# A change to a kernel

A Trainium2 kernel in raw Bass. Each change is traced through the code before it is run; then its result is given, and at the end why.

## The inputs

From the reference program:

~~~python
kernel_name = 'mk_conv_attn_hybrid_d2_conv_nhwc256_r4_748602'
~~~

The reference program's inputs, by name, type and shape:

~~~text
x: float32 [8, 16, 16, 64]
L0_conv_om_kernel: float32 [3, 3, 64, 27]
L0_conv_om_bias: float32 [27]
L0_conv_kernel: float32 [576, 64]
L0_conv_bias: float32 [1, 1, 1, 64]
L1_attn_ln_gamma: float32 [64]
L1_attn_ln_beta: float32 [64]
L1_attn_f_in_proj_w: float32 [256, 64]
L1_attn_f_conv_w: float32 [128, 1, 4]
L1_attn_f_conv_b: float32 [128]
L1_attn_f_x_proj_w: float32 [48, 128]
L1_attn_f_dt_proj_w: float32 [128, 16]
L1_attn_f_dt_proj_b: float32 [128]
L1_attn_f_A_log: float32 [128, 16]
L1_attn_f_D: float32 [128]
L1_attn_f_out_proj_w: float32 [64, 128]
L1_attn_b_in_proj_w: float32 [256, 64]
L1_attn_b_conv_w: float32 [128, 1, 4]
L1_attn_b_conv_b: float32 [128]
L1_attn_b_x_proj_w: float32 [48, 128]
L1_attn_b_dt_proj_w: float32 [128, 16]
L1_attn_b_dt_proj_b: float32 [128]
L1_attn_b_A_log: float32 [128, 16]
L1_attn_b_D: float32 [128]
L1_attn_b_out_proj_w: float32 [64, 128]
L1_ffn_W_gat: float32 [64, 16]
L1_ffn_att_src: float32 [4, 4]
L1_ffn_att_dst: float32 [4, 4]
L1_ffn_b_gat: float32 [16]
L1_ffn_ln_gamma: float32 [16]
L1_ffn_ln_beta: float32 [16]
L1_ffn_W1: float32 [4, 64, 128]
L1_ffn_b1: float32 [4, 128]
L1_ffn_W2: float32 [4, 128, 64]
L1_ffn_b2: float32 [4, 64]
L1_ffn_edge_index: int32 [2, 262144]
~~~

## The kernel

This version passes the check below. Parts that the changes do not touch are left out, as marked.

~~~python
from contextlib import ExitStack
import concourse.bass as bass
from concourse import mybir
P = 128
BATCH, HEIGHT, WIDTH, C = 8, 16, 16, 64
SEQ = HEIGHT * WIDTH
T = BATCH * SEQ
NT = T // P
K2 = 9
OM = 3 * K2
DI, DS, DTR, TAPS = 128, 16, 16, 4
SEQP = SEQ + 2 * (TAPS - 1)
HALF = T // 2
EDGES = 262144
EPP = EDGES // P
LAST = T - 1
HI, LO = 32, 64
HCH = 296
CHUNKS = [(e, min(HCH, EPP - e)) for e in range(0, EPP, HCH)]
CAP = 56
W = 56
ROUNDS = CAP // 8
OMQ = 4
TPQ = NT // OMQ
POOL_TAPS = 5
NPO = T // P
W_AT = (0, 10, 26, 44, W)
WCH = len(W_AT) - 1
WC_MAX = max(b - a for a, b in zip(W_AT, W_AT[1:]))
DVE_NODES = 11
HEADS, EXP = 4, 4
HE = HEADS * EXP
ROW = HE + HEADS
HID = 2 * C
LW = 32
BIG = 1.0e30
LEFT_COLUMN = 8 + (P // LW) * 33
LEFT_ROUND = 4 + 8 * LEFT_COLUMN
# ... lines 39 to 41 left out
ALU = mybir.AluOpType
ACT = mybir.ActivationFunctionType
AX = mybir.AxisListType.X
class Link:
    def __init__(self, eng, sem):
        self.eng, self.sem, self.n = eng, sem, 0
    def __call__(self, ins):
        self.go(ins)
        self.wait()
    def go(self, ins):
        self.n += 1
        ins.then_inc(self.sem, 1)
    def wait(self):
        self.eng.wait_ge(self.sem, self.n)
def program(nc, a, out):
    with ExitStack() as ctx:
        def sb(name, shape, dt=F32):
            return ctx.enter_context(nc.sbuf_tensor(name, shape, dt))
        def sem(name):
            return ctx.enter_context(nc.semaphore(name))
        ps = ctx.enter_context(nc.psum_tensor("ps", [P, 8, 512], F32))
        def banks(lo, n, parts=P):
            return ps[0:parts, lo:lo + n, :].rearrange("p b n -> p (b n)")
        class Arena:
            def __init__(self, name, words):
                self.mem, self.words, self.top = sb(name, [P, words]), words, 0
            def __call__(self, n, dt=F32, parts=P):
                lo, words = self.top, n if dt != BF16 else (n + 1) // 2
                self.top += words
                assert self.top <= self.words, self.top
                v = self.mem[0:parts, lo:lo + words]
                return v if dt == F32 else v.bitcast(dt)
        ident = sb("ident", [P, P])
        ones_f = sb("ones_f", [1, P])
# ... lines 76 to 84 left out
        tri = sb("tri", [P, P], BF16)
        sel = sb("sel", [96, 32], BF16)
        iota_j = sb("iota_j", [P, NPO])
        tiebreak = sb("tiebreak", [P, EXP, EXP])
        w_om2 = sb("w_om2", [P, 3, OM])
        w_om1 = sb("w_om1", [C, 3, OM])
        b_om = sb("b_om", [OM, 1])
        w_cv = sb("w_cv", [C, K2, C])
        b_cv = sb("b_cv", [1, C])
# ... lines 94 to 123 left out
        hi_b = sb("hi_b", [P, EPP], BF16)
        lo_b = sb("lo_b", [P, EPP], BF16)
# ... lines 126 to 136 left out
        src_idx = sb("src_idx", [P, W], I32)
        jslot = sb("jslot", [P, 2, W])
        pen = sb("pen", [P, NPO, W])
        hist_s = sb("hist_s", [P, LO])
        cnt4 = sb("cnt4", [P, 4, NPO])
        cnt = sb("cnt", [P, NPO])
        nleft = sb("nleft", [P, 2])
        nleft_i = sb("nleft_i", [1, 2], I32)
# ... lines 145 to 166 left out
        ar = Arena("arena", 26800)
        one_hi = ar(HI * HCH, BF16).rearrange("p (v e) -> p v e", v=HI)
        one_lo = ar(LO * HCH, BF16).rearrange("p (v e) -> p v e", v=LO)
        s_buf = [ar(K2 * SEQ).rearrange("p (k y x) -> p k y x", k=K2, x=WIDTH)]
        s_t = [ar(2 * K2 * P).rearrange("p (n q) -> p n q", n=2 * K2) for _ in range(2)]
        xk = [ar(2 * K2 * C).rearrange("p (t n) -> p t n", t=2) for _ in range(2)]
        wy = ar(NT * K2 * HEIGHT).rearrange("p (t k y) -> p t k y", t=NT, k=K2)
        ar.top = 0
        src_i = ar(EPP, I32)
        dst_i = ar(EPP, I32)
        e_tmp = ar(EPP)
        e_tm2 = ar(EPP)
        e_int = ar(EPP, I32)
        cw_b = [ar(TAPS * DI).rearrange("p (k c) -> p k c", k=TAPS) for _ in range(2)]
        x_dup = ar(NT * 2 * C).rearrange("p (t r c) -> p t r c", t=NT, r=2)
        om_t = s_t[1].rearrange("p n q -> p (n q)")[0:OM, 0:T]
        ar.top = 0
# ... lines 184 to 194 left out
        ar.top = loop_at
# ... lines 196 to 198 left out
        ar.top = x0_at
        ar.top = x1_at
# ... lines 201 to 204 left out
        ar.top = 0
# ... lines 206 to 208 left out
        ar.top = x0_at + 2 * T
# ... lines 210 to 215 left out
        ar.top = x1_at
# ... lines 217 to 219 left out
        def chunk_products(wc):
            return prod[:, 0:HE * NPO * wc].rearrange("p (h x j w) -> p h x j w", h=HEADS, x=EXP, j=NPO)
        def chunk_weights(wc):
            return e_c[:, 0:HEADS * NPO * wc].rearrange("p (h j w) -> p h j w", h=HEADS, j=NPO)
        ar.top = x1_at + T
        prod = ar(HE * NPO * WC_MAX)
        ar.top = x1_at + 2 * T
# ... lines 227 to 238 left out
        s_rows = [b.rearrange("p k y x -> p k (y x)") for b in s_buf]
# ... lines 240 to 249 left out
        t2 = br(NPO * C).rearrange("p (j c) -> p j c", j=NPO)
        res_d = nc.dram_tensor("res_scratch", [T, C], F32).ap()
        tab_d = nc.dram_tensor("node_rows", [T, ROW], F32).ap()
        cnt_d = nc.dram_tensor("hist_scratch", [4, T], F32).ap()
        left_d = nc.dram_tensor("left_scratch", [1, P * (ROW + 1)], F32).ap()
        names = """x_in edge_in wconv_in gb_in wmamba_in cw_in wffn_in att_in pool_step xdup_in ident_ready const_ready dve_step act_step
            xt_ready stats_ready pair_ready var_ready std_ready gn_ready xhat_ready xhat2_ready xc_ready
            omt_psum omt_ready om_ready om_read off_ready abs_step wx_ready
            hat_ready s_ready s2_ready st_psum st_ready xk_psum xk_ready conv_out t1_ready
            onehot_ready onehot_used hist_ready hist_out hist_back
            ln_var ln_std res_ready res_out res_back xn_ready xn2_ready xnt_psum xnt_ready taps_ready
            xs_psum xs_ready z_psum z_ready dbc_psum hi_ready rest_ready mid_ready bc_ready dt_psum
            dtw_psum dtw_ready sp_relu sp_abs sp_exp sp_ln dt_ready uu_ready nega_ready diag_ready
# ... lines 263 to 269 left out
        PRE = ("f_", "b_")
        edge_v = a["edges"].rearrange("r (p e) -> r p e", p=P)
        @block.sync
        def _(sp):
# ... lines 274 to 281 left out
            sp.dma_start(w_cv[:], a["kernel"].rearrange("(k c) n -> c k n", c=C)).then_inc(s["wconv_in"], 16)
            sp.dma_start(b_cv[:], a["bias"]).then_inc(s["wconv_in"], 16)
            sp.dma_start(src_i, edge_v[0]).then_inc(s["edge_in"], 16)
            sp.dma_start(dst_i, edge_v[1]).then_inc(s["edge_in"], 16)
# ... lines 286 to 312 left out
            sp.wait_ge(s["xn_ready"], NT // TPQ)
            sp.dma_start(resb, res_d.rearrange("(p j) c -> p j c", p=P)).then_inc(s["res_back"], 16)
            sp.wait_ge(s["hist_ready"], 1)
            sp.dma_start(cnt_d.rearrange("g (h l) -> (g h) l", l=LO), hist_s[:]).then_inc(s["hist_out"], 16)
            sp.wait_ge(s["hist_out"], 16)
            sp.dma_start(cnt4[:], cnt_d.rearrange("g (p j) -> p g j", p=P)).then_inc(s["hist_back"], 16)
            sp.wait_ge(s["h_ready"], 1)
            sp.dma_start(tab_d.rearrange("(p j) r -> p j r", p=P), hrow[:]).then_inc(s["tab_out"], 16)
            sp.wait_ge(s["tab_out"], 16)
# ... lines 322 to 329 left out
        def _(g):
# ... lines 331 to 348 left out
            k(g.iota(iota_x[:], pattern=[[0, 3], [1, 3], [-1, WIDTH]], base=-1, channel_multiplier=0,
                     allow_small_or_imprecise_dtypes=True))
            k(g.iota(iota_n[:], pattern=[[1, P]], base=0, channel_multiplier=0, allow_small_or_imprecise_dtypes=True))
            k(g.iota(iota_j[:], pattern=[[1, NPO]], base=0, channel_multiplier=0, allow_small_or_imprecise_dtypes=True))
            k(g.memset(tri[:], 1.0))
            k(g.affine_select(out=tri[:], in_=tri[:], compare_op=ALU.is_gt, fill=0.0, base=0,
                              pattern=[[1, P]], channel_multiplier=-1))
# ... lines 356 to 360 left out
            g.affine_select(out=tiebreak[:], in_=tiebreak[:], compare_op=ALU.is_gt, fill=0.0, base=0,
                            pattern=[[1, EXP], [-1, EXP]], channel_multiplier=0).then_inc(s["const_ready"], 1)
            for i in range(NT):
                if i % TPQ == 0:
                    g.wait_ge(s["wx_ready"], i // TPQ + 1)
                if i >= 2:
                    g.wait_ge(s["st_psum"], 3 * i - 3)
                kk = slice(K2 - POOL_TAPS, K2)
                g.tensor_tensor(s_buf[i % 2][:, kk], wy[:, i, kk].unsqueeze(3).to_broadcast([P, POOL_TAPS, HEIGHT, WIDTH]),
# ... lines 370 to 419 left out
        def _(pe):
# ... lines 421 to 427 left out
            pe.wait_ge(s["stats_ready"], 1)
            pe.matmul(ps[:, 4, 0:2 * BATCH], pairmat[:], ms[:].rearrange("p b s -> p (b s)"), start=True, stop=True).then_inc(s["pair_ready"], 1)
            pe.wait_ge(s["wconv_in"], 96)
            def om_chunk(q):
                pe.wait_ge(s["xhat_ready"], 2 * q + 2)
                pe.wait_ge(s["xhat2_ready"], 2 * q + 2)
                if q >= 2:
                    pe.wait_ge(s["omt_ready"], q - 1)
                o = ps[0:OM, (4, 7)[q % 2], :]
                for ky in range(3):
                    pe.matmul(o, w_om2[:, ky, :], xpad[:, 2 * q:2 * q + 2, ky:ky + HEIGHT, 0:WIDTH], start=(ky == 0), stop=False)
                for ky in range(3):
                    m = pe.matmul(o, w_om1[:, ky, :], xpad[0:C, 2 * q:2 * q + 2, ky:ky + HEIGHT, 2:2 + WIDTH], start=False, stop=(ky == 2))
                m.then_inc(s["omt_psum"], 1)
            def om_turn(q):
                pe.wait_ge(s["omt_ready"], q + 1)
                if q >= 2:
                    pe.wait_ge(s["om_read"], q - 1)
                for i in range(TPQ):
                    m = pe.transpose(ps[:, 5 + q % 2, OM * i:OM * i + OM], om_t[:, P * (TPQ * q + i):P * (TPQ * q + i) + P], ident[0:OM, 0:OM])
                m.then_inc(s["om_ready"], 1)
            def xk_part(n):
                b, tau, hf = n // 4, (n // 2) % 2, n % 2
                if n >= 1:
                    pe.wait_ge(s["xk_ready"], n)
                pe.matmul(ps[:, 7, 0:288], xc[:, b, P * tau:P * tau + P],
                          w_cv[:].rearrange("p k n -> p (k n)")[:, 288 * hf:288 * hf + 288], start=True, stop=True).then_inc(s["xk_psum"], 1)
            def conv_tail(i):
                b = i // 2
                pe.wait_ge(s["st_ready"], 3 * i + 3)
                pe.wait_ge(s["xk_ready"], 4 * b + 4)
                if i >= 2:
                    pe.wait_ge(s["t1_ready"], i - 1)
                else:
                    pe.wait_ge(s["om_read"], OMQ)
                o = ps[:, 5 + i % 2, 0:C]
                pe.matmul(o, ones_f[:], b_cv[:], start=True, stop=False)
                for t in range(K2):
                    for tau in range(2):
                        m = pe.matmul(o, s_t[i % 2][:, 2 * t + tau, :], xk[b % 2][:, tau, C * t:C * t + C],
                                      start=False, stop=(t == K2 - 1 and tau == 1))
                m.then_inc(s["conv_out"], 1)
            def hist_chunk(ch):
                pe.wait_ge(s["onehot_ready"], ch + 1)
                for e in range(0, CHUNKS[ch][1], 4):
                    for q in range(4):
                        m = pe.matmul(ps[32 * q:32 * q + 32, 4, 0:LO], one_hi[:, :, e + q], one_lo[:, :, e + q],
                                      start=(ch == 0 and e == 0), stop=(ch == len(CHUNKS) - 1 and e == CHUNKS[ch][1] - 4),
                                      tile_position=(0, 32 * q))
                m.then_inc(s["onehot_used"], 1)
            om_chunk(0)
            om_chunk(1)
# ... lines 480 to 488 left out
            for i in range(NT):
                pe.wait_ge(s["s_ready"], i + 1)
                pe.wait_ge(s["s2_ready"], i + 1)
                for q in range(3):
                    n = 3 * i + q
                    if n >= 2:
                        pe.wait_ge(s["st_ready"], n - 1)
                    for v in range(6):
                        t = 6 * q + v
                        m = pe.transpose(ps[:, 2 * (n % 2) + v // 4, (v % 4) * P:(v % 4) * P + P],
                                         s_rows[i % 2][:, t // 2, (t % 2) * P:(t % 2) * P + P], ident[:])
                    m.then_inc(s["st_psum"], 1)
                if i < NT - 2:
                    xk_part(4 + 2 * i)
                if i:
                    conv_tail(i - 1)
                if i < NT - 2:
                    xk_part(5 + 2 * i)
                if i % 2 == 0 and 1 <= i // 2 < len(CHUNKS):
                    hist_chunk(i // 2 - 1)
            conv_tail(NT - 1)
            pe.wait_ge(s["own_ready"], 1)
            pe.wait_ge(s["t1_ready"], NT - 1)
            for c in range(CAP):
                m = pe.matmul(ps[:, 5, 0:P], tri[:], own1[:, c, :], start=(c == 0), stop=(c == CAP - 1))
# ... lines 514 to 524 left out
            for d in range(2):
                pe.matmul(ps[:, 7, DI * d:DI * d + DI], xd_w[d][:], dp_w[d][:], start=True, stop=True).then_inc(s["dtw_psum"], 1)
            def project_x(d):
                for hf in range(2):
                    if d:
                        pe.wait_ge(s["rest_ready"], hf + 1)
                    for q in (2 * hf, 2 * hf + 1):
                        for j in range(TAPS // 2):
                            shift = 2 * j if d == 0 else TAPS + 1 - 2 * j
                            m = pe.matmul(ps[:, q, :], w_tap[d][:, j, :], xnt[:, 2 * q:2 * q + 2, shift:shift + SEQ],
                                          start=(j == 0), stop=(j == TAPS // 2 - 1))
                    m.then_inc(s["xs_psum"], 1)
            def project_z(d):
                for hf in range(2):
                    if d:
                        pe.wait_ge(s["sp_abs"], 2 + hf + 1)
                        pe.wait_ge(s["sp_relu"], 2 + hf + 1)
                    for q in (2 * hf, 2 * hf + 1):
                        m = pe.matmul(ps[:, 4 + q, :], in_w[d][0:C, DI:2 * DI], xnt[0:C, 2 * q:2 * q + 2, TAPS - 1:TAPS - 1 + SEQ],
                                      start=True, stop=True)
                    m.then_inc(s["z_psum"], 1)
# ... lines 546 to 578 left out
            def rows(d, hf, i0, n, e):
                pe.wait_ge(s["scan_ready"], n + 1)
                for q in range(2):
                    m = pe.matmul(ps[:, 6 * e + q, :], sel[:, i0].to_broadcast([96, P]),
                                  bc3[d][0:96, hf * HALF + 512 * q:hf * HALF + 512 * q + 512], start=True, stop=True)
                m.then_inc(s["b_psum"], 1)
            def rows_c(d, hf, i0, n):
                pe.wait_ge(s["c_ready"], n + 1)
                for q in range(2):
                    m = pe.matmul(ps[:, 2 + q, :], sel[:, i0].to_broadcast([96, P]),
                                  bc3[d][0:96, hf * HALF + 512 * q:hf * HALF + 512 * q + 512], start=True, stop=True)
                m.then_inc(s["c_psum"], 1)
            def add_state(n, e):
                pe.wait_ge(s["g_ready"], n + 3)
                for q in range(2):
                    m = pe.matmul(ps[:, 4 + q, :], ident[:], gg[e][:, 512 * q:512 * q + 512], start=False, stop=True, skip_group_check=True)
                m.then_inc(s["g_used"], 1)
            def first_rows(blk):
                d, hf = blk // 2, blk % 2
                pe.wait_ge(s["bc_ready"], d + 1)
                for e in range(2):
                    rows(d, hf, slice(e, e + 1), 16 * blk + e, e)
                    rows_c(d, hf, slice(DS + e, DS + e + 1), 16 * blk + e)
# ... lines 602 to 677 left out
        def _(act):
# ... lines 679 to 684 left out
            for b in range(BATCH):
                f(xpad[C:P, b, 1:1 + HEIGHT, 0:WIDTH], ps[C:P, b // 2, (b % 2) * SEQ:(b % 2) * SEQ + SEQ].rearrange("p (y x) -> p y x", x=WIDTH),
                  ACT.Identity, scale=gnv[C:P, 1, b:b + 1], bias=gnv[C:P, 2, b:b + 1]).then_inc(s["xhat2_ready"], 1)
            act.wait_ge(s["xhat_ready"], BATCH)
            f(xc.rearrange("p b (y x) -> p b y x", x=WIDTH), xpad[0:C, :, 1:1 + HEIGHT, 1:1 + WIDTH], ACT.Copy).then_inc(s["xc_ready"], 1)
            def om_copy(q):
                act.wait_ge(s["omt_psum"], q + 1)
                f(om_t[:, 512 * q:512 * q + 512], ps[0:OM, (4, 7)[q % 2], :], ACT.Identity, bias=b_om[:]).then_inc(s["omt_ready"], 1)
            def hats(q):
                ii = slice(TPQ * q, TPQ * q + TPQ)
                act.wait_ge(s["off_ready"], q + 1)
                f(wx[:, ii], wx[:, ii], ACT.Abs, bias=pl[:]).then_inc(s["abs_step"], 1)
                f(wy[:, ii], wy[:, ii], ACT.Abs, bias=ph[:]).then_inc(s["abs_step"], 1)
                act.wait_ge(s["abs_step"], 2 * q + 1)
                f(wx[:, ii], wx[:, ii], ACT.Relu, scale=-1.0, bias=1.0)
                act.wait_ge(s["abs_step"], 2 * q + 2)
                f(wy[:, ii], wy[:, ii], ACT.Relu, scale=-1.0, bias=1.0)
                f(msk[:, ii], om[:, ii, 2 * K2:OM], ACT.Sigmoid).then_inc(s["hat_ready"], 1)
            om_copy(0)
            om_copy(1)
            hats(0)
            om_copy(2)
            om_copy(3)
            def xk_copy(n):
                b, tau, hf = n // 4, (n // 2) % 2, n % 2
                act.wait_ge(s["xk_psum"], n + 1)
                if b >= 2:
                    act.wait_ge(s["conv_out"], 2 * b - 2)
                f(xk[b % 2][:, tau, 288 * hf:288 * hf + 288], ps[:, 7, 0:288], ACT.Copy).then_inc(s["xk_ready"], 1)
            def ln_root(n):
                sl = slice(TPQ * (n // 2), TPQ * (n // 2) + TPQ)
                act.wait_ge(s["ln_var"], n + 1)
                f(lns[:, 4, sl], lns[:, 3, sl], ACT.Sqrt).then_inc(s["ln_std"], 1)
            for n in range(4):
                xk_copy(n)
            for i in range(NT):
                if i >= 2:
                    act.wait_ge(s["conv_out"], i - 1)
                for q in range(3):
                    n = 3 * i + q
                    act.wait_ge(s["st_psum"], n + 1)
                    f(s_t[i % 2][:, 6 * q:6 * q + 6, :].rearrange("p n q -> p (n q)"), banks(2 * (n % 2), 2)[:, 0:6 * P], ACT.Copy).then_inc(s["st_ready"], 1)
                if i < NT - 2:
                    xk_copy(4 + 2 * i)
                    xk_copy(5 + 2 * i)
                if 1 <= i < OMQ:
                    hats(i)
                if i >= 6 and i % TPQ in (2, 3):
# ... lines 733 to 736 left out
            for part in range(2):
                sl = slice(0, NT - TPQ) if part == 0 else slice(NT - TPQ, NT)
                act.wait_ge(s["xn_ready"], 3 + part)
                f(xn2[:, sl, 0, :], x_tok[:, sl], ACT.Copy)
                f(xn2[:, sl, 1, :], x_tok[:, sl], ACT.Copy).then_inc(s["xn2_ready"], 1)
# ... lines 742 to 745 left out
            for part in range(2):
                act.wait_ge(s["xnt_psum"], part + 1)
                bb = slice(0, 6) if part == 0 else slice(6, 8)
                for r in range(2):
                    rr = slice(C * r, C * r + C)
                    f(xnt[rr, bb, TAPS - 1 - r:TAPS - 1 - r + SEQ], ps[rr, 3 * part:3 + part, :].rearrange("p b n -> p (b n)").rearrange("p (b s) -> p b s", s=SEQ),
                      ACT.Identity, scale=gb[rr, 0:1], bias=gb[rr, 1:2]).then_inc(s["xnt_ready"], 1)
            act.wait_ge(s["wmamba_in"], 2 * 8 * 16)
            for d in range(2):
# ... lines 755 to 759 left out
            def silu_z(d):
                for hf in range(2):
                    act.wait_ge(s["z_psum"], 2 * d + hf + 1)
                    f(zs[d][:, cols[hf]], banks(4 + 2 * hf, 2), ACT.Silu).then_inc(s["z_ready"], 1)
# ... lines 764 to 814 left out
            def hidden(n):
                q, e = n // EXP, n % EXP
                act.wait_ge(s["hid_psum"], n + 1)
                if n >= 2:
                    act.wait_ge(s["eo_psum"], n - 1)
                f(hid[n % 2], ps[:, 6 + n % 2, :], ACT.Gelu, bias=b1[:, e:e + 1]).then_inc(s["hid_ready"], 1)
                if e == 0 and q:
                    act.wait_ge(s["eo_psum"], 4 * q)
                    f(eo[:, 4 * q - 4:4 * q].rearrange("p j e c -> p (j e c)"), banks(4 * ((q - 1) % 2), 2), ACT.Copy).then_inc(s["eo_read"], 1)
# ... lines 824 to 850 left out
        def _(v):
            k = Link(v, s["dve_step"])
            def bc(ap, axis, n):
                shape = list(ap.unsqueeze(axis).shape)
                shape[axis] = n
                return ap.unsqueeze(axis).to_broadcast(shape)
# ... lines 857 to 896 left out
            for d in range(2):
                ts(diag_d[d][:], ident[:], vec[d][:, 2:3], None, ALU.mult).then_inc(s["diag_ready"], 1)
            v.wait_ge(s["edge_in"], 32)
            k.go(v.tensor_copy(e_tmp, src_i))
# ... lines 901 to 903 left out
            def read_om(q):
                v.wait_ge(s["om_ready"], q + 1)
                v.tensor_copy(om[:, TPQ * q:TPQ * q + TPQ].rearrange("p t n -> p (t n)"), ps[:, 5 + q % 2, 0:TPQ * OM]).then_inc(s["om_read"], 1)
            def offsets(q):
                ii = slice(TPQ * q, TPQ * q + TPQ)
                for i2 in range(2):
                    jj = slice(TPQ * q + i2, TPQ * q + TPQ, 2)
                    k.go(tt(wy[:, jj], bc(om[:, jj, 0:2 * K2:2], 3, HEIGHT),
                            bc(iota_y[:, i2, :].rearrange("p (k y) -> p k y", k=K2), 1, TPQ // 2), ALU.add))
                tt(wx[:, ii], bc(om[:, ii, 1:2 * K2:2], 3, WIDTH), bc(iota_x[:], 1, TPQ), ALU.add).then_inc(s["off_ready"], 1)
            def masks(q):
                ii = slice(TPQ * q, TPQ * q + TPQ)
                v.wait_ge(s["hat_ready"], q + 1)
                k(ts(msk[:, ii], msk[:, ii], 2.0, None, ALU.mult))
                tt(wx[:, ii], wx[:, ii], bc(msk[:, ii], 3, WIDTH), ALU.mult).then_inc(s["wx_ready"], 1)
            read_om(0)
            v.wait_ge(s["om_read"], 1)
            offsets(0)
            k(ts(e_tmp, e_tmp, float(LAST), None, ALU.is_lt))
            k.go(stt(out=lo_b[:], in0=e_tmp, scalar=float(LO), in1=e_int, op0=ALU.mult, op1=ALU.add))
            k(stt(out=e_tm2, in0=e_tm2, scalar=float(T), in1=e_tmp, op0=ALU.is_lt, op1=ALU.mult))
            k(stt(out=keys[:, 0:EPP], in0=keys[:, 0:EPP], scalar=1.0, in1=e_tm2, op0=ALU.add, op1=ALU.mult))
            k(ts(e_int, dst_i, 6, None, ALU.arith_shift_right))
            k.go(v.tensor_copy(hi_b[:], e_int))
            read_om(1)
            def conv_sum(i):
                v.wait_ge(s["conv_out"], i + 1)
                tt(x_tok[:, i, :], x_tok[:, i, :], ps[:, 5 + i % 2, 0:C], ALU.add).then_inc(s["t1_ready"], 1)
            def norm(dst, src, diff, sq, st, n, width, out_sem):
                k(v.tensor_reduce(out=st[:, 0, :], in_=src, axis=AX, op=ALU.add))
# ... lines 934 to 945 left out
            def center(sl, src):
                k(v.tensor_reduce(out=lns[:, 0, sl], in_=src, axis=AX, op=ALU.add))
                k(ts(lns[:, 1, sl], lns[:, 0, sl], 1.0 / C, None, ALU.mult))
                k(tt(lnd, src, bc(lns[:, 1, sl], 2, C), ALU.subtract))
                k(tt(lsq, lnd, lnd, ALU.mult))
                k(v.tensor_reduce(out=lns[:, 2, sl], in_=lsq, axis=AX, op=ALU.add))
                ts(lns[:, 3, sl], lns[:, 2, sl], 1.0 / C, 1e-5, ALU.mult, ALU.add).then_inc(s["ln_var"], 1)
            def ln_first(g):
                sl = slice(TPQ * g, TPQ * g + TPQ)
                center(sl, x_tok[:, sl])
            def ln_second(g):
                sl = slice(TPQ * g, TPQ * g + TPQ)
                v.wait_ge(s["ln_std"], 2 * g + 1)
                k(v.reciprocal(lns[:, 5, sl], lns[:, 4, sl]))
                k(tt(un, lnd, bc(lns[:, 5, sl], 2, C), ALU.mult))
                tt(x_tok[:, sl], x_tok[:, sl], un, ALU.add).then_inc(s["res_ready"], 1)
                center(sl, un)
            def ln_end(g):
                sl = slice(TPQ * g, TPQ * g + TPQ)
                v.wait_ge(s["ln_std"], 2 * g + 2)
                k(v.reciprocal(lns[:, 5, sl], lns[:, 4, sl]))
                v.wait_ge(s["res_out"], 16 * g + 16)
                tt(x_tok[:, sl], lnd, bc(lns[:, 5, sl], 2, C), ALU.mult).then_inc(s["xn_ready"], 1)
            def onehots(ch, part):
                e0, en = CHUNKS[ch]
                if ch and part == 0:
                    v.wait_ge(s["onehot_used"], ch)
                for x in range(part * (HI + LO) // 2, (part + 1) * (HI + LO) // 2):
                    if x < HI:
                        m = ts(one_hi[:, x, 0:en], hi_b[:, e0:e0 + en], float(x), None, ALU.is_equal)
                    else:
                        m = ts(one_lo[:, x - HI, 0:en], lo_b[:, e0:e0 + en], float(x - HI), None, ALU.is_equal)
                    if x < HI + LO - 1:
                        k.go(m)
                    else:
                        m.then_inc(s["onehot_ready"], 1)
            def extract(r):
                k(v.max(out=comp[:, 8 * r:8 * r + 8], in_=keys[:, 0:EPP]))
                k.go(v.match_replace(out=keys[:, 0:EPP], in_to_replace=comp[:, 8 * r:8 * r + 8], in_values=keys[:, 0:EPP], imm_value=0.0))
            for i in range(NT):
                if i % TPQ == 0:
                    masks(i // TPQ)
                    v.wait_ge(s["wx_ready"], i // TPQ + 1)
                if i >= 2:
                    v.wait_ge(s["st_psum"], 3 * i - 3)
                kk = slice(0, K2 - POOL_TAPS)
                tt(s_buf[i % 2][:, kk], bc(wy[:, i, kk], 3, WIDTH), bc(wx[:, i, kk], 2, HEIGHT), ALU.mult).then_inc(s["s_ready"], 1)
                if i == 0:
                    v.wait_ge(s["x_in"], 16)
                    read_om(2)
                    read_om(3)
                    v.wait_ge(s["om_read"], OMQ)
                if 1 <= i < OMQ:
                    offsets(i)
                if i >= 3:
                    conv_sum(i - 3)
                g = i // TPQ - 1
                if g >= 0 and i % TPQ == 2:
                    v.wait_ge(s["t1_ready"], TPQ * g + TPQ)
                    ln_first(g)
                elif g >= 0 and i % TPQ == 3:
                    ln_second(g)
                elif g >= 1 and i % TPQ == 0:
                    ln_end(g - 1)
                if i % 2 and 1 <= i // 2 <= ROUNDS:
                    k.wait()
                    extract(i // 2 - 1)
                if 1 <= i <= 2 * len(CHUNKS):
                    onehots((i - 1) // 2, (i - 1) % 2)
            k.wait()
            k(ts(key_i[:], comp, -1.0, None, ALU.add))
            k(ts(int_a[:, 0, :], key_i[:], 15, None, ALU.arith_shift_right))
            k(v.tensor_copy(owner[:], int_a[:, 0, :]))
# ... lines 1019 to 1027 left out
            conv_sum(NT - 3)
            v.wait_ge(s["st_psum"], 3 * NT)
            tt(own1, bc(iota_n[:], 1, CAP), bc(owner_b[:], 2, P), ALU.is_equal).then_inc(s["own_ready"], 1)
            conv_sum(NT - 2)
            ln_end(2)
            conv_sum(NT - 1)
            v.wait_ge(s["t1_ready"], NT)
            ln_first(3)
            ln_second(3)
# ... lines 1037 to 1039 left out
            v.sem_inc(s["base_read"], 1)
            k(tt(look, own1, bc(base_b[:], 1, CAP), ALU.mult))
            v.wait_ge(s["onehot_used"], len(CHUNKS))
            v.tensor_copy(hist_s[:], ps[:, 4, 0:LO]).then_inc(s["hist_ready"], 1)
            for r in range(2):
                rr = slice(C * r, C * r + C)
                k(v.memset(xnt[rr, :, 0:TAPS - 1 - r], 0.0))
# ... lines 1047 to 1058 left out
            for d in range(2):
# ... lines 1060 to 1063 left out
                if d == 0:
# ... lines 1065 to 1075 left out
                    k(tt(jslot[:, 0, :], jslot[:, 0, :], ell_i[:, 2, :], ALU.add))
                    stt(out=src_idx[:], in0=jslot[:, 1, :], scalar=16.0, in1=ell_i[:, 1, :], op0=ALU.mult, op1=ALU.add).then_inc(s["idx_ready"], 1)
                    k(tt(pen[:], bc(jslot[:, 0, :], 1, NPO), bc(iota_j[:], 2, W), ALU.is_equal))
                    k(ts(pen[:], pen[:], 1.0, BIG, ALU.subtract, ALU.mult))
# ... lines 1080 to 1096 left out
            def no_decay(d):
                first = 0 if d == 0 else SEQ - 1
                k(v.memset(da[0].rearrange("p (b s) -> p b s", s=SEQ)[:, :, first:first + 1], 0.0))
                v.memset(da[1].rearrange("p (b s) -> p b s", s=SEQ)[:, :, first:first + 1], 0.0).then_inc(s["da_zero"], 1)
            def scan_state(blk, n, e):
                d, c0 = blk // 2, (blk % 2) * HALF
                b = banks(6 * e, 2)
                v.wait_ge(s["b_psum"], n + 1)
                tt(b, uu[d][:, c0:c0 + HALF], b, ALU.mult).then_inc(s["b_made"], 1)
                v.wait_ge(s["da_ready"], n + 1)
                v.wait_ge(s["g_ready"], n + 1)
                v.wait_ge(s["b_made"], n + 1)
                o, x0, x1 = hh[e], da[e], b
                if d:
                    o, x0, x1 = o[:, ::-1], x0[:, ::-1], x1[:, ::-1]
                v.tensor_tensor_scan(o, x0, x1, 0.0, ALU.mult, ALU.add).then_inc(s["scan_ready"], 1)
            def gated(blk):
                d, c0 = blk // 2, (blk % 2) * HALF
                v.wait_ge(s["g_used"], 16 * blk + 18)
                tt(zs[d][:, c0:c0 + HALF], zs[d][:, c0:c0 + HALF], banks(4, 2), ALU.mult).then_inc(s["yg_ready"], 1)
# ... lines 1117 to 1153 left out
            k(tt(atmp[:], hrow[:, :, 0:HE], bc(att[:, 0, :], 1, NPO), ALU.mult))
            v.tensor_reduce(out=hrow[:, :, HE:ROW], in_=atmp[:].rearrange("p j (h x) -> p j h x", h=HEADS), axis=AX, op=ALU.add).then_inc(s["h_ready"], 1)
            tt(v_tok, d_tok, bc(lns[:, 5, :], 2, C), ALU.mult).then_inc(s["v_ready"], 1)
            v.wait_ge(s["h_ready"], 1)
# ... lines 1158 to 1160 left out
            def lrelu(dst, src):
                return stt(out=dst, in0=src, scalar=0.2, in1=src, op0=ALU.mult, op1=ALU.max)
            v.wait_ge(s["hist_back"], 16)
            v.wait_ge(s["last_in"], 16)
            k(v.tensor_reduce(out=cnt[:], in_=cnt4[:].rearrange("p g j -> p j g"), axis=AX, op=ALU.add))
            k(ts(gs[:, 0, :], cnt[:], 0.5, 1.0, ALU.is_gt, ALU.subtract))
            k(ts(gs[:, 0, :], gs[:, 0, :], BIG, None, ALU.mult))
            k(tt(g2[:], bc(gs[:, 0, :], 1, HEADS), bc(last[:, HE:ROW], 2, NPO), ALU.add))
# ... lines 1169 to 1186 left out
            def flat(x):
                return x.rearrange("p h j w -> p (h j) w")
# ... lines 1189 to 1214 left out
                def step(ins):
                    done[0] += 1
                    ins.then_inc(s["left_step"], 1)
                    v.wait_ge(s["left_step"], at + done[0])
# ... lines 1219 to 1297 left out
INS = ["x", "om_kernel", "om_bias", "kernel", "bias", "edges", "ln_gb", "w_gat", "att", "rows16", "w1", "b1", "w2", "b2"] + [
# ... lines 1299 to 1301 left out
    def c(v):
        return np.ascontiguousarray(v)
# ... lines 1304 to 1315 left out
        def m(n):
            return np.asarray(w["L1_attn_" + p + n])
# ... lines 1318 to 1326 left out
def kernel(**inputs):
    import numpy as np
    import concourse.bacc as bacc
    from concourse.bass_utils import run_bass_kernel_spmd
    nc = bacc.Bacc("TRN2", target_bir_lowering=False, num_devices=1)
    arrays = laid_out(**{n: np.asarray(v) for n, v in inputs.items()})
    a = {n: nc.dram_tensor("dram_" + n, arrays[n].shape, mybir.dt.from_np(arrays[n].dtype), kind="ExternalInput").ap() for n in INS}
    out = nc.dram_tensor("out", [T, C], F32, kind="ExternalOutput").ap()
    program(nc, a, out)
    r = run_bass_kernel_spmd(nc, [{"dram_" + n: arrays[n] for n in INS}], core_ids=[0])
    return r.results[0]["out"].reshape(BATCH, HEIGHT, WIDTH, C)
~~~

## The check

Each version is built for the chip and then run in the instruction-level simulator with its race detector on. The run must end, and the outputs must be finite and agree with the reference within bounds. A version can fail by a data race, a semaphore race, a deadlock, NaN or inf, wrong values, a read of memory that it has not written, or a refusal by the build. The simulator fills memory that was never written with NaN and refuses most reads of bytes that still belong to an earlier tile.

## Change 1, to the kernel above

~~~diff
--- before.py
+++ after.py
@@ -85,6 +85,7 @@
         tri = sb("tri", [P, P], BF16)
         sel = sb("sel", [96, 32], BF16)
         iota_j = sb("iota_j", [P, NPO])
+        step_b = sb("step_b", [P, HI])
         tiebreak = sb("tiebreak", [P, EXP, EXP])
         w_om2 = sb("w_om2", [P, 3, OM])
         w_om1 = sb("w_om1", [C, 3, OM])
@@ -137,8 +138,8 @@
         src_idx = sb("src_idx", [P, W], I32)
         jslot = sb("jslot", [P, 2, W])
         pen = sb("pen", [P, NPO, W])
-        hist_s = sb("hist_s", [P, LO])
-        cnt4 = sb("cnt4", [P, 4, NPO])
+        hist_s = sb("hist_s", [P, 2, LO])
+        cnt8 = sb("cnt8", [P, 8, NPO])
         cnt = sb("cnt", [P, NPO])
         nleft = sb("nleft", [P, 2])
         nleft_i = sb("nleft_i", [1, 2], I32)
@@ -177,6 +178,7 @@
         e_tmp = ar(EPP)
         e_tm2 = ar(EPP)
         e_int = ar(EPP, I32)
+        keys_x = ar(EPP)
         cw_b = [ar(TAPS * DI).rearrange("p (k c) -> p k c", k=TAPS) for _ in range(2)]
         x_dup = ar(NT * 2 * C).rearrange("p (t r c) -> p t r c", t=NT, r=2)
         om_t = s_t[1].rearrange("p n q -> p (n q)")[0:OM, 0:T]
@@ -250,13 +252,13 @@
         t2 = br(NPO * C).rearrange("p (j c) -> p j c", j=NPO)
         res_d = nc.dram_tensor("res_scratch", [T, C], F32).ap()
         tab_d = nc.dram_tensor("node_rows", [T, ROW], F32).ap()
-        cnt_d = nc.dram_tensor("hist_scratch", [4, T], F32).ap()
+        cnt_d = nc.dram_tensor("hist_scratch", [8, T], F32).ap()
         left_d = nc.dram_tensor("left_scratch", [1, P * (ROW + 1)], F32).ap()
         names = """x_in edge_in wconv_in gb_in wmamba_in cw_in wffn_in att_in pool_step xdup_in ident_ready const_ready dve_step act_step
             xt_ready stats_ready pair_ready var_ready std_ready gn_ready xhat_ready xhat2_ready xc_ready
-            omt_psum omt_ready om_ready om_read off_ready abs_step wx_ready
+            omt_psum omt_ready om_ready om_read off_ready hi_made abs_step wx_ready
             hat_ready s_ready s2_ready st_psum st_ready xk_psum xk_ready conv_out t1_ready
-            onehot_ready onehot_used hist_ready hist_out hist_back
+            onehot_ready steps_ready onehot_used hist_ready hist_out hist_back
             ln_var ln_std res_ready res_out res_back xn_ready xn2_ready xnt_psum xnt_ready taps_ready
             xs_psum xs_ready z_psum z_ready dbc_psum hi_ready rest_ready mid_ready bc_ready dt_psum
             dtw_psum dtw_ready sp_relu sp_abs sp_exp sp_ln dt_ready uu_ready nega_ready diag_ready
@@ -313,9 +315,13 @@
             sp.wait_ge(s["xn_ready"], NT // TPQ)
             sp.dma_start(resb, res_d.rearrange("(p j) c -> p j c", p=P)).then_inc(s["res_back"], 16)
             sp.wait_ge(s["hist_ready"], 1)
-            sp.dma_start(cnt_d.rearrange("g (h l) -> (g h) l", l=LO), hist_s[:]).then_inc(s["hist_out"], 16)
-            sp.wait_ge(s["hist_out"], 16)
-            sp.dma_start(cnt4[:], cnt_d.rearrange("g (p j) -> p g j", p=P)).then_inc(s["hist_back"], 16)
+            cnt_v = cnt_d.rearrange("g (h l) -> g h l", l=LO)
+            for q in range(4):
+                sp.dma_start(cnt_v[q], hist_s[HI * q:HI * q + HI, 0, :]).then_inc(s["hist_out"], 16)
+                sp.dma_start(cnt_v[4 + q, 0:HI - 1], hist_s[HI * q + 1:HI * q + HI, 1, :]).then_inc(s["hist_out"], 16)
+                sp.dma_start(cnt_v[4 + q, HI - 1:HI], hist_s[HI * q:HI * q + 1, 0, :]).then_inc(s["hist_out"], 16)
+            sp.wait_ge(s["hist_out"], 16 * 12)
+            sp.dma_start(cnt8[:], cnt_d.rearrange("g (p j) -> p g j", p=P)).then_inc(s["hist_back"], 16)
             sp.wait_ge(s["h_ready"], 1)
             sp.dma_start(tab_d.rearrange("(p j) r -> p j r", p=P), hrow[:]).then_inc(s["tab_out"], 16)
             sp.wait_ge(s["tab_out"], 16)
@@ -349,6 +355,7 @@
             k(g.iota(iota_x[:], pattern=[[0, 3], [1, 3], [-1, WIDTH]], base=-1, channel_multiplier=0,
                      allow_small_or_imprecise_dtypes=True))
             k(g.iota(iota_n[:], pattern=[[1, P]], base=0, channel_multiplier=0, allow_small_or_imprecise_dtypes=True))
+            k(g.iota(step_b[:], pattern=[[-2, HI]], base=1, channel_multiplier=0, allow_small_or_imprecise_dtypes=True))
             k(g.iota(iota_j[:], pattern=[[1, NPO]], base=0, channel_multiplier=0, allow_small_or_imprecise_dtypes=True))
             k(g.memset(tri[:], 1.0))
             k(g.affine_select(out=tri[:], in_=tri[:], compare_op=ALU.is_gt, fill=0.0, base=0,
@@ -452,23 +459,34 @@
                     pe.wait_ge(s["xk_ready"], n)
                 pe.matmul(ps[:, 7, 0:288], xc[:, b, P * tau:P * tau + P],
                           w_cv[:].rearrange("p k n -> p (k n)")[:, 288 * hf:288 * hf + 288], start=True, stop=True).then_inc(s["xk_psum"], 1)
-            def conv_tail(i):
+            def conv_part(i, part):
                 b = i // 2
-                pe.wait_ge(s["st_ready"], 3 * i + 3)
-                pe.wait_ge(s["xk_ready"], 4 * b + 4)
-                if i >= 2:
-                    pe.wait_ge(s["t1_ready"], i - 1)
-                else:
-                    pe.wait_ge(s["om_read"], OMQ)
                 o = ps[:, 5 + i % 2, 0:C]
-                pe.matmul(o, ones_f[:], b_cv[:], start=True, stop=False)
-                for t in range(K2):
-                    for tau in range(2):
-                        m = pe.matmul(o, s_t[i % 2][:, 2 * t + tau, :], xk[b % 2][:, tau, C * t:C * t + C],
-                                      start=False, stop=(t == K2 - 1 and tau == 1))
-                m.then_inc(s["conv_out"], 1)
+                if part == 0:
+                    pe.wait_ge(s["st_ready"], 3 * i + 3)
+                    pe.wait_ge(s["xk_ready"], 4 * b + 4)
+                    if i >= 2:
+                        pe.wait_ge(s["t1_ready"], i - 1)
+                    else:
+                        pe.wait_ge(s["om_read"], OMQ)
+                    pe.matmul(o, ones_f[:], b_cv[:], start=True, stop=False)
+                for n in range(K2 * part, K2 * part + K2):
+                    t, tau = n // 2, n % 2
+                    m = pe.matmul(o, s_t[i % 2][:, n, :], xk[b % 2][:, tau, C * t:C * t + C], start=False, stop=(n == 2 * K2 - 1))
+                if part:
+                    m.then_inc(s["conv_out"], 1)
+            def turn_s(i, q):
+                n = 3 * i + q
+                if n >= 2:
+                    pe.wait_ge(s["st_ready"], n - 1)
+                for v in range(6):
+                    t = 6 * q + v
+                    m = pe.transpose(ps[:, 2 * (n % 2) + v // 4, (v % 4) * P:(v % 4) * P + P],
+                                     s_rows[i % 2][:, t // 2, (t % 2) * P:(t % 2) * P + P], ident[:])
+                m.then_inc(s["st_psum"], 1)
             def hist_chunk(ch):
                 pe.wait_ge(s["onehot_ready"], ch + 1)
+                pe.wait_ge(s["steps_ready"], ch + 1)
                 for e in range(0, CHUNKS[ch][1], 4):
                     for q in range(4):
                         m = pe.matmul(ps[32 * q:32 * q + 32, 4, 0:LO], one_hi[:, :, e + q], one_lo[:, :, e + q],
@@ -489,24 +507,21 @@
             for i in range(NT):
                 pe.wait_ge(s["s_ready"], i + 1)
                 pe.wait_ge(s["s2_ready"], i + 1)
-                for q in range(3):
-                    n = 3 * i + q
-                    if n >= 2:
-                        pe.wait_ge(s["st_ready"], n - 1)
-                    for v in range(6):
-                        t = 6 * q + v
-                        m = pe.transpose(ps[:, 2 * (n % 2) + v // 4, (v % 4) * P:(v % 4) * P + P],
-                                         s_rows[i % 2][:, t // 2, (t % 2) * P:(t % 2) * P + P], ident[:])
-                    m.then_inc(s["st_psum"], 1)
+                turn_s(i, 0)
+                turn_s(i, 1)
+                if 1 <= i < NT - 1:
+                    xk_part(3 + 2 * i)
+                if i:
+                    conv_part(i - 1, 0)
+                turn_s(i, 2)
+                if i:
+                    conv_part(i - 1, 1)
                 if i < NT - 2:
                     xk_part(4 + 2 * i)
-                if i:
-                    conv_tail(i - 1)
-                if i < NT - 2:
-                    xk_part(5 + 2 * i)
                 if i % 2 == 0 and 1 <= i // 2 < len(CHUNKS):
                     hist_chunk(i // 2 - 1)
-            conv_tail(NT - 1)
+            conv_part(NT - 1, 0)
+            conv_part(NT - 1, 1)
             pe.wait_ge(s["own_ready"], 1)
             pe.wait_ge(s["t1_ready"], NT - 1)
             for c in range(CAP):
@@ -715,6 +730,18 @@
                 sl = slice(TPQ * (n // 2), TPQ * (n // 2) + TPQ)
                 act.wait_ge(s["ln_var"], n + 1)
                 f(lns[:, 4, sl], lns[:, 3, sl], ACT.Sqrt).then_inc(s["ln_std"], 1)
+            def steps(n, lo, hi):
+                ch, part = n // 2, n % 2
+                e0, en = CHUNKS[ch]
+                if part == 0 and lo == 0:
+                    if ch == 0:
+                        act.wait_ge(s["hi_made"], 1)
+                    else:
+                        act.wait_ge(s["onehot_used"], ch)
+                for x in range(part * HI // 2 + lo, part * HI // 2 + hi):
+                    m = f(one_hi[:, x, 0:en], hi_b[:, e0:e0 + en], ACT.Sign, scale=2.0, bias=step_b[:, x:x + 1])
+                if part and hi == HI // 2:
+                    m.then_inc(s["steps_ready"], 1)
             for n in range(4):
                 xk_copy(n)
             for i in range(NT):
@@ -724,9 +751,12 @@
                     n = 3 * i + q
                     act.wait_ge(s["st_psum"], n + 1)
                     f(s_t[i % 2][:, 6 * q:6 * q + 6, :].rearrange("p n q -> p (n q)"), banks(2 * (n % 2), 2)[:, 0:6 * P], ACT.Copy).then_inc(s["st_ready"], 1)
+                    if q == 1 and 1 <= i < NT - 1:
+                        xk_copy(3 + 2 * i)
+                    if 1 <= i <= 2 * len(CHUNKS):
+                        steps(i - 1, (0, 5, 10)[q], (5, 10, 16)[q])
                 if i < NT - 2:
                     xk_copy(4 + 2 * i)
-                    xk_copy(5 + 2 * i)
                 if 1 <= i < OMQ:
                     hats(i)
                 if i >= 6 and i % TPQ in (2, 3):
@@ -920,11 +950,12 @@
             v.wait_ge(s["om_read"], 1)
             offsets(0)
             k(ts(e_tmp, e_tmp, float(LAST), None, ALU.is_lt))
-            k.go(stt(out=lo_b[:], in0=e_tmp, scalar=float(LO), in1=e_int, op0=ALU.mult, op1=ALU.add))
+            k(stt(out=keys_x, in0=e_tm2, scalar=float(T), in1=e_tmp, op0=ALU.is_ge, op1=ALU.max))
+            k.go(stt(out=lo_b[:], in0=keys_x, scalar=float(LO), in1=e_int, op0=ALU.mult, op1=ALU.add))
             k(stt(out=e_tm2, in0=e_tm2, scalar=float(T), in1=e_tmp, op0=ALU.is_lt, op1=ALU.mult))
             k(stt(out=keys[:, 0:EPP], in0=keys[:, 0:EPP], scalar=1.0, in1=e_tm2, op0=ALU.add, op1=ALU.mult))
             k(ts(e_int, dst_i, 6, None, ALU.arith_shift_right))
-            k.go(v.tensor_copy(hi_b[:], e_int))
+            v.tensor_copy(hi_b[:], e_int).then_inc(s["hi_made"], 1)
             read_om(1)
             def conv_sum(i):
                 v.wait_ge(s["conv_out"], i + 1)
@@ -970,12 +1001,9 @@
                 e0, en = CHUNKS[ch]
                 if ch and part == 0:
                     v.wait_ge(s["onehot_used"], ch)
-                for x in range(part * (HI + LO) // 2, (part + 1) * (HI + LO) // 2):
-                    if x < HI:
-                        m = ts(one_hi[:, x, 0:en], hi_b[:, e0:e0 + en], float(x), None, ALU.is_equal)
-                    else:
-                        m = ts(one_lo[:, x - HI, 0:en], lo_b[:, e0:e0 + en], float(x - HI), None, ALU.is_equal)
-                    if x < HI + LO - 1:
+                for x in range(part * LO // 2, (part + 1) * LO // 2):
+                    m = ts(one_lo[:, x, 0:en], lo_b[:, e0:e0 + en], float(x), None, ALU.is_equal)
+                    if x < LO - 1:
                         k.go(m)
                     else:
                         m.then_inc(s["onehot_ready"], 1)
@@ -1000,18 +1028,18 @@
                 if i >= 3:
                     conv_sum(i - 3)
                 g = i // TPQ - 1
-                if g >= 0 and i % TPQ == 2:
-                    v.wait_ge(s["t1_ready"], TPQ * g + TPQ)
-                    ln_first(g)
-                elif g >= 0 and i % TPQ == 3:
+                if g >= 0 and i % TPQ == 3:
                     ln_second(g)
-                elif g >= 1 and i % TPQ == 0:
-                    ln_end(g - 1)
                 if i % 2 and 1 <= i // 2 <= ROUNDS:
                     k.wait()
                     extract(i // 2 - 1)
                 if 1 <= i <= 2 * len(CHUNKS):
                     onehots((i - 1) // 2, (i - 1) % 2)
+                if g >= 0 and i % TPQ == 2:
+                    v.wait_ge(s["t1_ready"], TPQ * g + TPQ)
+                    ln_first(g)
+                elif g >= 1 and i % TPQ == 0:
+                    ln_end(g - 1)
             k.wait()
             k(ts(key_i[:], comp, -1.0, None, ALU.add))
             k(ts(int_a[:, 0, :], key_i[:], 15, None, ALU.arith_shift_right))
@@ -1040,7 +1068,8 @@
             v.sem_inc(s["base_read"], 1)
             k(tt(look, own1, bc(base_b[:], 1, CAP), ALU.mult))
             v.wait_ge(s["onehot_used"], len(CHUNKS))
-            v.tensor_copy(hist_s[:], ps[:, 4, 0:LO]).then_inc(s["hist_ready"], 1)
+            k.go(v.tensor_copy(hist_s[:, 0, :], ps[:, 4, 0:LO]))
+            ts(hist_s[:, 1, :], ps[:, 4, 0:LO], -1.0, None, ALU.mult).then_inc(s["hist_ready"], 1)
             for r in range(2):
                 rr = slice(C * r, C * r + C)
                 k(v.memset(xnt[rr, :, 0:TAPS - 1 - r], 0.0))
@@ -1162,7 +1191,8 @@
                 return stt(out=dst, in0=src, scalar=0.2, in1=src, op0=ALU.mult, op1=ALU.max)
             v.wait_ge(s["hist_back"], 16)
             v.wait_ge(s["last_in"], 16)
-            k(v.tensor_reduce(out=cnt[:], in_=cnt4[:].rearrange("p g j -> p j g"), axis=AX, op=ALU.add))
+            k(v.tensor_reduce(out=cnt[:], in_=cnt8[:].rearrange("p g j -> p j g"), axis=AX, op=ALU.add))
+            k(ts(cnt[:], cnt[:], 0.5, None, ALU.mult))
             k(ts(gs[:, 0, :], cnt[:], 0.5, 1.0, ALU.is_gt, ALU.subtract))
             k(ts(gs[:, 0, :], gs[:, 0, :], BIG, None, ALU.mult))
             k(tt(g2[:], bc(gs[:, 0, :], 1, HEADS), bc(last[:, HE:ROW], 2, NPO), ALU.add))
~~~

### Trace

1. The hunks in order.
   - `step_b` [P,32] is added. `hist_s` grows to [P,2,64] and `cnt4` becomes `cnt8` [P,8,16].
   - `keys_x` enters the second arena layout, moving `cw_b` and `x_dup` up by 2048 words.
   - `cnt_d` becomes [8,T]. Semaphores `hi_made` and `steps_ready` are new.
   - SP: twelve DMAs into `cnt_d`, a wait for 192, one load to `cnt8`.
   - Pool: an iota for `step_b`.
   - PE: `conv_tail` splits into `conv_part`, `turn_s` appears, `hist_chunk` gains a wait, and the `xk_part` order changes (banks 0-3, 5/6, 7, 4).
   - ACT: `steps` writes `one_hi`; `xk_copy` is reordered.
   - DVE: `lo_b` from `keys_x`, `hi_b` with `hi_made`, `onehots` only for `one_lo`, `ln_first` and `ln_end` later, two histogram reads, halving of `cnt`.

2. Arithmetic. `scale=2.0, bias=step_b[:, x:x + 1]` gives 2·hi+1−2x, odd and never zero, so Sign is +1 for hi≥x and −1 otherwise. With S_x the sum per bin, count[x] = (S_x − S_{x+1})/2; for x=31, S_32 = −S_0, giving (S_31+S_0)/2. Rows `cnt_v[q]` hold S_0..S_31, `cnt_v[4+q, 0:31]` hold −S_1..−S_31, and row 31 holds +S_0. The reduce sums eight and multiplies by 0.5. All values are integers up to 524288, exact in fp32.

3. Would hi≥32 be miscounted, having matched nothing before and now giving +1 everywhere? `keys_x = max(e_tm2 >= T, e_tmp)` pushes `lo_b` to 64..127, which no `one_lo` column matches, so such an edge contributes zero. That `e_tm2` holds the float destination is set in lines left out; its later use `is_lt` T is consistent with it. A negative destination would give −1 in bin 31, but nothing printed suggests negative edges.

4. Arena. Words: `one_hi` 0–4736, `one_lo` 4736–14208, `s_buf[0]` 14208–16512. Second layout: `src_i` 0, `dst_i` 2048, `e_tmp` 4096, `e_tm2` 6144, `e_int` 8192, `keys_x` 10240–12288, `cw_b` 12288–13312, `x_dup` 13312–15360. `x_dup` now overlaps `s_buf[0]`, which it did not before (11264–13312). First writes there are Pool and DVE at i=0, behind `wx_ready` ≥ 1. That follows `hat_ready`, `off_ready`, `om_read`, `om_ready`, `omt_psum` and the normalised input, which needs the transposed `x_dup`. The readers themselves are left out, but as the source of the normalisation they precede it. `cw_b` stays inside `one_lo` (columns 51–57), written in part 1 as before.

5. ACT now overwrites `src_i`, `dst_i` and part of `e_tmp` at i=1. It first waits `hi_made`. Before `hi_b`, every reader is followed by a `k(...)` that waits the whole `dve_step` count. Therefore the reads are complete. `hi_b`'s own read of `e_int` precedes `one_lo` writes on the same FIFO engine, with `read_om` and an `om_read` wait between.

6. Is `step_b` written before ACT reads it? Pool waits on each `k(...)`, then later raises `s2_ready`; PE waits it before `st_psum`, and ACT waits `st_psum` ahead of `steps`. Closed by that chain.

7. `steps` trips: seven chunks, i=1..14. i=1: n=0, x 0–4, 5–9, 10–15. i=2: x 16–31, `steps_ready`=1. i=3 q=0 waits `onehot_used` ≥ 1, raised by PE's `hist_chunk(0)` at the end of i=2, needing `onehot_ready` 1 (DVE i=2) and `steps_ready` 1 (ACT i=2). i=13 waits 6, from PE i=12. i=14 gives `steps_ready`=7. The seventh `hist_chunk` call is in lines left out.

8. `xk` sequence. PE: i=0 part 4; i=1 parts 5, 6; i=13 parts 29, 30; i=14 part 31. ACT copies in the same order, the odd one after its q=1 copy. `xk_part(5)` waits `xk_ready` 5, given by copy 4 in ACT i=0. `xk_copy(8)` waits `conv_out` 2, from `conv_part(1,1)` in PE i=2, issued before `xk_part(8)`. In general copy 4b falls at i=2b−2 and conv 2b−3 is finished there.

9. Could the `t1_ready` wait, now before `turn_s(i, 2)`, form a cycle? PE i needs `t1_ready` i−2, from `conv_sum(i-3)` in DVE i, whose waits are `st_psum` 3i−3 and `conv_out` i−2, both from PE before i. DVE i=7 runs `ln_second(0)`, needing `ln_std` from ACT's i=6 tail (partly left out); that needs `ln_var` from `ln_first` at the end of DVE 6 and PE 6 work, which needs only `conv_sum(3)` from DVE 6. DVE 8's `ln_end(0)` needs ACT 7, which needs `onehot_used` 3 from PE 6. DVE 6 issues `onehots(2,1)` before `ln_first`, so every edge points backwards.

10. PSUM. A convolution group in bank 5 or 6 stays open across `turn_s(i, 2)`, which writes banks 0–3. The Trainium skill's PSUM page confines `first_mm` clearing to the written bank and quadrants, so the partial sum survives. `s_t[i % 2]` is rewritten only after `conv_out` ≥ i−1, and the open group reads the other buffer.

11. Histogram tail. Both reads of bank 4 follow `onehot_used` 7. `hist_ready` sits on the second; the first is earlier in the strict FIFO on the same engine. The DMA shapes are [32,64], [31,64] and [1,64] on both sides. 12×16 = 192 is the full total, so a partial completion cannot satisfy the wait. `cnt8` is [128,8,16] on both sides.

12. Moved DVE blocks. `ln_first` and `ln_end` keep their waits; `extract` still begins with `k.wait()`, covering earlier `k.go` calls. The dropped `k.go` count on `hi_b` concerned a DVE read that no longer exists.

13. Sizes: the new tiles add 128+256+256 bytes per partition; the total cannot be formed. Sign with a [P,1] fp32 bias is an ordinary ACTIVATE.

14. No fault found. The riskiest new access is ACT's overwrite of the edge arrays, closed by `act.wait_ge(s["hi_made"], 1)`; next is `x_dup` over `s_buf[0]`, closed by the `wx_ready` chain. Remaining doubt lies in lines left out. The version is expected to pass.

Verdict before the run: it passes the check (chance of passing: 80 in 100).

### Result

The version passed the check. It also gave the right result on a Trainium2 chip.

## Why change 1 passed

A near version deadlocked:

~~~text
DeadlockException: Deadlock detected!
simulate(): machine quiescent with 59 timeline(s) still parked — deadlock:
  core 0 I-193: parked on SemWait { wait: SyncWait { sync_type: semaphore, id: 130, ant_name: Some("wx_ready"), wait_mode: sem_ge_imm, wait_value: Some(2), wait_reg: None }, receive_overhead_ns: 8 }
  core 0 I-4390: parked on SemWait { wait: SyncWait { sync_type: semaphore, id: 138, ant_name: Some("conv_out"), wait_mode: sem_ge_imm, wait_value: Some(2), wait_reg: None }, receive_overhead_ns: 8 }
[cut]
~~~

From that version to this one:

~~~diff
--- before.py
+++ after.py
@@ -510,13 +510,13 @@
                 turn_s(i, 0)
                 turn_s(i, 1)
-                if i < NT - 2:
-                    xk_part(4 + 2 * i)
+                if 1 <= i < NT - 1:
+                    xk_part(3 + 2 * i)
                 if i:
                     conv_part(i - 1, 0)
                 turn_s(i, 2)
-                if i < NT - 2:
-                    xk_part(5 + 2 * i)
                 if i:
                     conv_part(i - 1, 1)
+                if i < NT - 2:
+                    xk_part(4 + 2 * i)
                 if i % 2 == 0 and 1 <= i // 2 < len(CHUNKS):
                     hist_chunk(i // 2 - 1)
@@ -752,8 +752,10 @@
                     act.wait_ge(s["st_psum"], n + 1)
                     f(s_t[i % 2][:, 6 * q:6 * q + 6, :].rearrange("p n q -> p (n q)"), banks(2 * (n % 2), 2)[:, 0:6 * P], ACT.Copy).then_inc(s["st_ready"], 1)
-                    if i < NT - 2 and q < 2:
-                        xk_copy(4 + 2 * i + q)
+                    if q == 1 and 1 <= i < NT - 1:
+                        xk_copy(3 + 2 * i)
                     if 1 <= i <= 2 * len(CHUNKS):
                         steps(i - 1, (0, 5, 10)[q], (5, 10, 16)[q])
+                if i < NT - 2:
+                    xk_copy(4 + 2 * i)
                 if 1 <= i < OMQ:
                     hats(i)
@@ -1027,11 +1029,6 @@
                     conv_sum(i - 3)
                 g = i // TPQ - 1
-                if g >= 0 and i % TPQ == 2:
-                    v.wait_ge(s["t1_ready"], TPQ * g + TPQ)
-                    ln_first(g)
-                elif g >= 0 and i % TPQ == 3:
+                if g >= 0 and i % TPQ == 3:
                     ln_second(g)
-                elif g >= 1 and i % TPQ == 0:
-                    ln_end(g - 1)
                 if i % 2 and 1 <= i // 2 <= ROUNDS:
                     k.wait()
@@ -1039,4 +1036,9 @@
                 if 1 <= i <= 2 * len(CHUNKS):
                     onehots((i - 1) // 2, (i - 1) % 2)
+                if g >= 0 and i % TPQ == 2:
+                    v.wait_ge(s["t1_ready"], TPQ * g + TPQ)
+                    ln_first(g)
+                elif g >= 1 and i % TPQ == 0:
+                    ln_end(g - 1)
             k.wait()
             k(ts(key_i[:], comp, -1.0, None, ALU.add))
~~~

The place most easily broken is the loop through bank 7: PE `xk_part(n)` waits `xk_ready` n, ACT `xk_copy(n)` for batch b >= 2 waits `conv_out` 2b-2, and `conv_part(i - 1, 1)` raises `conv_out`.

In the near version, PE at i=2 issued `xk_part(8)`, `conv_part(1, 0)`, `turn_s(2, 2)`, `xk_part(9)`, and only then `conv_part(1, 1)`. `xk_part(9)` waits `xk_ready` 9, which is `xk_copy(8)`. That copy waits `conv_out` 2, which is `conv_part(1, 1)`, queued behind `xk_part(9)`. The message fits: I-4390 is parked on `conv_out` >= 2. I-193, on `wx_ready` >= 2, is likely Pool at i=4, stalled downstream.

Here `xk_part(4 + 2 * i)` stands after `conv_part(i - 1, 1)`, and `xk_copy(4 + 2 * i)` after ACT's q loop. At i=2 PE issues part 7, whose copy has b=1 and no `conv_out` wait, finishes conv 1, then issues part 8. Part 9 comes at i=3, when `conv_out` 2 needs nothing queued behind it. In general copy 4b falls at i=2b-2, where conv 2b-3 is already ahead of part 4b.

The deciding rule comes from the code: a wait must not depend on an increment later in the same in-order stream.

The trace in hindsight. Step 8 decided it: it placed `xk_part(8)` after `conv_part(1,1)` and generalised to copy 4b.

Step 5 is false in "overwrites src_i, dst_i and part of e_tmp at i=1": columns 0 to 15 take 16 x 148 = 2368 words, so i=1 covers `src_i` and the first 320 words of `dst_i`; the rest, with `e_tmp` words 4096 to 4736, falls at i=2.

Step 9 is false in "needs only conv_sum(3) from DVE 6": PE at i=6 also waits `s_ready` 7 from DVE, `s2_ready` 7, and `onehot_ready` 3 in `hist_chunk(2)`. Its list of DVE waits, `st_psum` and `conv_out`, also omits the `hat_ready` wait of `masks` at i=4, 8 and 12, which is harmless because ACT raises it at i=1 to 3.

Steps 3, 4, 6, 7 and 9 rested partly on left-out lines. The pass settles the doubts about large destinations, the `x_dup` overlap and the seventh chunk for the checked inputs.

To carry over. When split PE work is interleaved with copies that free a shared bank, list each engine's order for the first trip where a copy waits on a later product, here i=2, and check that no wait needs an increment queued behind it.
